# A change to a kernel

A Trainium2 kernel in raw Bass. Each change is traced through the code before it is run; then its result is given, and at the end why.

## The inputs

From the reference program:

~~~python
kernel_name = 'mk_recurrent_d2_jaxref_r4_f5de78'
~~~

The reference program's inputs, by name, type and shape:

~~~text
L0_attn_x: float32 [8, 512, 256]
L0_attn_w_qkv: float32 [768, 256]
L0_attn_w_swiglu: float32 [512, 256]
L0_attn_w_out: float32 [256, 256]
L0_ffn_router_w1: float32 [256, 128]
L0_ffn_router_w2: float32 [128, 16]
L0_ffn_w1: float32 [16, 256, 512]
L0_ffn_w2: float32 [16, 256, 512]
L0_ffn_w3: float32 [16, 512, 256]
L1_attn_ln_scale: float32 [256]
L1_attn_ln_bias: float32 [256]
L1_attn_wq: float32 [256, 256]
L1_attn_wk: float32 [256, 256]
L1_attn_wv: float32 [256, 256]
L1_ffn_Wr: float32 [256, 8]
L1_ffn_rb: float32 [8]
L1_ffn_W1: float32 [8, 256, 512]
L1_ffn_W2: float32 [8, 512, 256]
L1_ffn_W3: float32 [8, 256, 512]
L1_ffn_Ws1: float32 [256, 512]
L1_ffn_Ws2: float32 [512, 256]
L1_ffn_Ws3: float32 [256, 512]
~~~

## The kernel

This version passes the check below. Parts that the changes do not touch are left out, as marked.

~~~python
import numpy as np
import concourse.bass as bass
from concourse import mybir
from contextlib import ExitStack
F32 = mybir.dt.float32
F32R = mybir.dt.float32r
I32 = mybir.dt.int32
U32 = mybir.dt.uint32
ALU = mybir.AluOpType
ACT = mybir.ActivationFunctionType
AX = mybir.AxisListType
P = 128
NB, S, D = 8, 512, 256
NTOK = NB * S
T = S // P
# ... lines 16 to 23 left out
NH, HD = 16, 16
QH = 4
NQ = NH // QH
ROW = D + 2
LN_EPS, LN1_EPS, RMS_EPS, CUM_EPS = 1e-5, 1e-6, 1.1920929e-07, 1e-6
def at(ap, i):
    names = "abcdef"[: len(ap.shape) - 1]
    inner = " ".join(names[1:])
    return ap[bass.ds(i, 1)].rearrange(f"o {names[0]} {inner} -> (o {names[0]}) {inner}")
# ... lines 33 to 38 left out
class Steps:
    def __init__(self, eng, sem, per_turn, turn):
        self.eng, self.sem, self.per_turn, self.base, self.n = eng, sem, per_turn, turn * per_turn, 0
# ... lines 42 to 44 left out
    def wait(self, back=0):
# ... lines 46 to 51 left out
    def sb(self, name, shape, dt=F32):
        return self.ctx.enter_context(self.nc.sbuf_tensor(self.tag + name, list(shape), dt))
    def banks(self, n):
        return [self.ctx.enter_context(self.nc.psum_tensor(f"{self.tag}bank{i}", [P, 512], F32)) for i in range(n)]
    def sem(self, name):
        return self.ctx.enter_context(self.nc.semaphore(self.tag + name))
def product3(nc, out, a, b, pairs, first=True, last=True):
# ... lines 59 to 70 left out
def layer0_mixer(nc, R, k, x_b, xn_b, s0_b, f_b, xs_g, none_rows, wqkv_d, wsw_d, wout_d, rw1_d, rw2_d):
    sb, sem = R.sb, R.sem
# ... lines 73 to 79 left out
    scale, r2 = sb("scale", [P, T, 2]), sb("r2", [P, T])
# ... lines 81 to 84 left out
    B = R.banks(8)
# ... lines 86 to 99 left out
    with nc.Block() as block:
# ... lines 101 to 111 left out
            def turn(n, c):
                if n is not None:
                    sp.wait_ge(xn_done, n)
                    sp.dma_start(x[:], at(x_b, n)).then_inc(x_in, 16)
                if c is None:
                    load_weights()
                if c is not None:
                    sp.wait_ge(xn_out, (c + 1) * 16)
                    sp.wait_ge(s0_done, c)
                    sp.dma_start(xres[:], at(xn_b, c)).then_inc(xres_in, 16)
                    zero(c)
                if n is not None:
                    sp.wait_ge(xn_done, n + 1)
                    sp.dma_start(at(xn_b, n), xn[:]).then_inc(xn_out, 16)
                if c is not None:
                    sp.wait_ge(s0_done, c + 1)
                    sp.dma_start(at(s0_b, c), s0[:]).then_inc(s0_out, 16)
# ... lines 129 to 133 left out
        def _(pe):
            def turn(n, c):
# ... lines 136 to 143 left out
                if c is not None:
                    for t in range(T):
# ... lines 146 to 155 left out
                        if t:
                            before = wkv[:, 0, :] if t == 1 else sums[:, t - 2, :]
# ... lines 158 to 210 left out
        def _(act):
            def turn(n, c):
# ... lines 213 to 237 left out
                if n is not None:
# ... lines 239 to 244 left out
                    for t in range(T):
                        nc.scalar.activation(eq[:, t, :], qkv[:, t, 0:D], ACT.Exp, scale=scale[:, t, 0:1]).then_inc(eq_done, 1)
            turns(act, turn)
        @block.gpsimd
        def _(pool):
            nc.gpsimd.memset(half[:], -0.5).then_inc(half_set, 1)
            pool.wait_ge(half_set, 1)
            def turn(n, c):
# ... lines 253 to 268 left out
                own.wait()
                own.step(nc.gpsimd.tensor_tensor(s[1][:, 0:T], s[0][:, 0:T], mv[:, :, 1], ALU.mult))
                own.wait()
                land(pool, k)
                own.step(nc.gpsimd.tensor_scalar(s[2][:, 0:T], s[1][:, 0:T], RMS_EPS, None, ALU.add))
                own.wait()
                pool.wait_ge(kv_done, T * n)
                own.step(nc.gpsimd.tensor_tensor(r2[:], s[2][:, 0:T], half[:, 0:T], ALU.pow))
                own.wait()
# ... lines 278 to 282 left out
                own.wait()
# ... lines 284 to 286 left out
                own.wait()
                land(pool, k)
                own.step(nc.gpsimd.tensor_scalar(s[6], s[5], RMS_EPS, None, ALU.add))
                own.wait()
                own.step(nc.gpsimd.tensor_tensor(s[7], s[6], half[:], ALU.pow))
                own.wait()
# ... lines 293 to 295 left out
                nc.gpsimd.tensor_tensor(scale[:, :, 1], z[:, :, 1], r2[:], ALU.mult).then_inc(scale_done, 1)
# ... lines 297 to 299 left out
        def _(dve):
            def turn(n, c):
                if n is not None:
# ... lines 303 to 306 left out
                    own.wait()
# ... lines 308 to 316 left out
                if c is not None:
                    own = Steps(dve, dve2, 3 * T, c)
                    for t in range(T):
# ... lines 320 to 323 left out
                        own.wait()
                        own.step(nc.vector.scalar_tensor_tensor(den[:, t % 2, :], bank[:, 0:D], CUM_EPS, tmp[:, t % 2, :], ALU.add, ALU.add))
                        own.wait()
                        own.step(nc.vector.reciprocal(rec[:, t % 2, :], den[:, t % 2, :]))
                        own.wait()
# ... lines 329 to 363 left out
def choose_tokens(nc, R, k):
    sb, sem = R.sb, R.sem
    BE = NB * E0
    assert BE == P and 2 * CAP == P
    prob, prob2, ex = sb("prob", [P, S]), sb("prob2", [P, S]), sb("ex", [P, S])
    neg_max, total, inv = sb("neg_max", [P, 1]), sb("total", [P, 1]), sb("inv", [P, 1])
    best, place = sb("best", [P, CAP]), sb("place", [P, CAP], U32)
    row0, row0f = sb("row0", [P, 1], I32), sb("row0f", [P, 1])
    rows, share = sb("rows", [P, 2, CAP]), sb("share", [P, 2, CAP])
    wsum, wsum2, winv = sb("wsum", [P, 1]), sb("wsum2", [P, 1]), sb("winv", [P, 1])
    B = R.banks(3)
    row0_done, lgT, exp_done, listed, listedT, own_sem, placed, nm = [sem(n) for n in ("row0_done", "lgT", "exp_done", "listed", "listedT", "dve", "placed", "nm")]
    with nc.Block() as block:
# ... lines 377 to 380 left out
        def _(pe):
# ... lines 382 to 386 left out
            nc.tensor.transpose(B[2][:, 0:P], share[:].rearrange("p a c -> p (a c)"), k.ident[:]).then_inc(listedT, 1)
        @block.scalar
        def _(act):
            act.wait_ge(nm, 1)
            nc.scalar.activation(ex[:], B[0][:], ACT.Exp, bias=neg_max[:], accum_out=total[:]).then_inc(exp_done, 1)
        @block.vector
        def _(dve):
# ... lines 394 to 396 left out
            own.wait()
            own.step(nc.vector.tensor_copy(row0f[:], row0[:]))
            dve.wait_ge(lgT, 1)
            nc.vector.tensor_reduce(neg_max[:], B[0][:], AX.X, ALU.max, negate=True).then_inc(nm, 1)
            dve.wait_ge(exp_done, 1)
            own.step(nc.vector.reciprocal(inv[:], total[:]))
            own.wait()
            own.step(nc.vector.tensor_scalar(prob[:], ex[:], inv[:], None, ALU.mult))
            own.wait()
            src, dst = prob, prob2
            for r in range(CAP // 8):
                eight = best[:, 8 * r:8 * r + 8]
                own.step(nc.vector.max(eight, src[:]))
                own.wait()
                own.step(nc.vector.max_index(place[:, 8 * r:8 * r + 8], eight, src[:]))
                own.step(nc.vector.match_replace(dst[:], eight, src[:], -1.0))
                own.wait()
                src, dst = dst, src
            own.step(nc.vector.tensor_reduce(wsum[:], best[:], AX.X, ALU.add))
            own.wait()
            own.step(nc.vector.tensor_scalar(wsum2[:], wsum[:], 1e-9, None, ALU.add))
            own.wait()
            own.step(nc.vector.reciprocal(winv[:], wsum2[:]))
            own.wait()
# ... lines 421 to 423 left out
            nc.vector.tensor_scalar(rows[:, 1, :], place[:], row0f[:], None, ALU.add).then_inc(listed, 1)
# ... lines 425 to 432 left out
def layer0_experts(nc, R, k, xn_rows, f_rows, w1_d, w2_d, w3_d):
    sb, sem = R.sb, R.sem
# ... lines 435 to 442 left out
    B = R.banks(8)
# ... lines 444 to 447 left out
        sem(n) for n in ("xT_ps", "x_hi", "x_lo", "w_hi", "w_lo", "up_ps", "sg_done", "h_done", "h_hi", "h_lo", "y_ps", "y_done")]
# ... lines 449 to 454 left out
    with nc.Block() as block:
        @block.sync
        def _(sp):
            def load(e):
                for buf, src in zip(raw, (w1_d, w2_d, w3_d)):
                    sp.dma_start(buf[:], at(src, e)).then_inc(w_in, 16)
# ... lines 461 to 472 left out
            def turn(e, j, u, last):
                if not last:
                    pool.wait_ge(xT_ps, e + 1)
                    fetch(e + 1)
                pool.wait_ge(f_out, 16 * ST * e)
                land(pool, k)
                nc.gpsimd.tensor_copy(slot_b[:], col(k.slot_row, e)).then_inc(slot_b_set, 1)
                pool.wait_ge(slot_b_set, e + 1)
                pool.wait_ge(y_done, e + 1)
                land(pool, k)
                for t in range(ST):
                    nc.gpsimd.indirect_dma_start(f_rows, bass.IndirectOffsetOnAxis(slot_b[:, t:t + 1], 0), y[:, t, :], None,
                                                 compute_op=ALU.add).then_inc(f_out, 16)
# ... lines 486 to 497 left out
            def turn(e, j, u, last):
                pe.wait_ge(w_lo, 3 * (e + 1))
                pe.wait_ge(x_lo, e + 1)
                for f in range(FC):
                    gate, value = B[2 + 2 * (f % 2)], B[3 + 2 * (f % 2)]
                    pe.wait_ge(h_done, FC * e + max(f - 1, 0))
                    for bank, w in ((gate, w1), (value, w2)):
                        ins = product3(nc, bank[:, 0:S], w[u], xT, [((slice(None), c, slice(f * P, (f + 1) * P)), (slice(None), c)) for c in range(DC)])
                    ins.then_inc(up_ps, 1)
                if not last:
                    transpose_x(e + 1)
                pe.wait_ge(y_done, e)
                for t in range(ST):
                    for f in range(FC):
                        if t == 0:
                            pe.wait_ge(h_lo, FC * e + f + 1)
                        ins = product3(nc, B[6 + t // 2][:, (t % 2) * D:(t % 2 + 1) * D], hT, w3[u],
                                       [((slice(None), f, slice(t * P, (t + 1) * P)), (slice(None), f))], f == 0, f == FC - 1)
                    if t % 2 or t == ST - 1:
                        ins.then_inc(y_ps, 1)
# ... lines 518 to 520 left out
        def _(act):
            def high_w(e, u):
                act.wait_ge(w_in, 3 * 16 * (e + 1))
                for src, w in zip(raw, (w1, w2, w3)):
                    nc.scalar.activation(w[u][0][:], src[:], ACT.Copy).then_inc(w_hi, 1)
            def high_x(e):
                act.wait_ge(xT_ps, e + 1)
                act.wait_ge(up_ps, FC * e)
                for c in range(DC):
                    nc.scalar.activation(xT[0][:, c, :], B[c][:, 0:S], ACT.Copy).then_inc(x_hi, 1)
            def high_h(e, f):
# ... lines 532 to 534 left out
                nc.scalar.activation(hT[0][:, f, :], h[:, f % 2, :], ACT.Copy).then_inc(h_hi, 1)
            def turn(e, j, u, last):
                for f in range(FC):
                    act.wait_ge(up_ps, FC * e + f + 1)
                    nc.scalar.activation(sg[:, f % 2, :], B[2 + 2 * (f % 2)][:, 0:S], ACT.Silu).then_inc(sg_done, 1)
                    if f:
                        high_h(e, f - 1)
                high_h(e, FC - 1)
                if not last:
                    high_x(e + 1)
                    high_w(e + 1, 1 - u)
# ... lines 546 to 549 left out
        def _(dve):
            def low_w(e, u):
                for i, (src, w) in enumerate(zip(raw, (w1, w2, w3))):
                    dve.wait_ge(w_hi, 3 * e + i + 1)
                    nc.vector.tensor_tensor(w[u][1][:], src[:], w[u][0][:].bitcast(F32), ALU.subtract).then_inc(w_lo, 1)
# ... lines 555 to 559 left out
            def low_h(e, f):
                dve.wait_ge(h_hi, FC * e + f + 1)
                nc.vector.tensor_tensor(hT[1][:, f, :], h[:, f % 2, :], hT[0][:, f, :].bitcast(F32), ALU.subtract).then_inc(h_lo, 1)
            def turn(e, j, u, last):
                for f in range(FC):
                    dve.wait_ge(sg_done, FC * e + f + 1)
                    if f >= 2:
                        dve.wait_ge(h_lo, FC * e + f - 1)
                    nc.vector.tensor_tensor(h[:, f % 2, :], B[3 + 2 * (f % 2)][:, 0:S], sg[:, f % 2, :], ALU.mult).then_inc(h_done, 1)
                    if f:
                        low_h(e, f - 1)
                low_h(e, FC - 1)
                if not last:
                    low_x(e + 1)
                    low_w(e + 1, 1 - u)
                dve.wait_ge(f_out, 16 * ST * e)
                for t in range(ST):
                    if t % 2 == 0:
                        dve.wait_ge(y_ps, YP * e + t // 2 + 1)
                    ins = nc.vector.tensor_scalar(y[:, t, :], B[6 + t // 2][:, (t % 2) * D:(t % 2 + 1) * D],
                                                  col(k.slot_share, e)[:, t:t + 1], None, ALU.mult)
                ins.then_inc(y_done, 1)
# ... lines 582 to 584 left out
def layer1_prepare(nc, R, k, x_b, s0_b, f0_b, xn_b, v_b, fs_b, qk_d, w):
    sb, sem = R.sb, R.sem
# ... lines 587 to 597 left out
    B = R.banks(8)
# ... lines 599 to 603 left out
        sem(n) for n in ("g_done", "sg0_done", "x1_done", "veps_done", "rstd_done", "ra_done", "xn_done", "xa_done", "xas_done", "xall_done", "tr_ps", "tr_sb",
                         "lg_ps", "lg_sb", "v_set", "v_ps", "v_sb", "qk_ps", "hi_done", "lo_done", "up_ps", "sg_done", "h_done", "y_ps",
                         "y_sb", "dve1", "pool1", "half_set")]
# ... lines 607 to 613 left out
    with nc.Block() as block:
        @block.sync
        def _(sp):
            loads = [(wq, w["wq"]), (wk, w["wk"]), (wv, w["wv"]), (wr, w["Wr"]), (ws1, w["Ws1"]), (ws3, w["Ws3"]), (ws2, w["Ws2"]),
                     (lnw, w["lnw"]), (lnb, w["lnb"]), (lnw_row, w["lnw_row"]), (lnb_row, w["lnb_row"])]
            def load_x(n):
                for buf, src in ((x, x_b), (s0, s0_b), (f0, f0_b)):
                    sp.dma_start(buf[:], at(src, n)).then_inc(x_in, 16)
# ... lines 622 to 626 left out
            def turn(n, c):
                if c is not None:
                    for i in range(2 * DC):
                        u = i % 2
                        sp.wait_ge(hi_done, 2 * DC * c + i + 1)
                        sp.dma_start(at(qk_d[i], c), hi[:, u, :].bitcast(F32)).then_inc(part_out[u], 16)
                        sp.wait_ge(lo_done, 2 * DC * c + i + 1)
                        sp.dma_start(at(qk_d[2 * DC + i], c), lo[:, u, :].bitcast(F32)).then_inc(part_out[u], 16)
                    sp.wait_ge(v_sb, T * (c + 1))
                    sp.dma_start(at(v_b, c), v[:].rearrange("p t h d -> p t (h d)")).then_inc(v_out, 16)
                if n is not None:
                    sp.wait_ge(xn_done, n + 1)
                    sp.dma_start(at(xn_b, n), xn[:]).then_inc(xn_out, 16)
                    if not (isinstance(n, int) and n == LAST):
                        load_x(n + 1)
                if c is not None:
                    sp.wait_ge(y_sb, 2 * (c + 1))
                    sp.dma_start(at(fs_b, c), fs[:]).then_inc(fs_out, 16)
# ... lines 645 to 649 left out
            sp.wait_ge(xn_out, 16 * NB)
            sp.wait_ge(v_out, 16 * NB)
            sp.wait_ge(fs_out, 16 * NB)
            for u in range(2):
                sp.wait_ge(part_out[u], 4 * 16 * NB)
# ... lines 655 to 712 left out
        def _(act):
            def turn(n, c):
                if c is not None:
                    for i in range(2 * DC):
                        act.wait_ge(qk_ps, 2 * DC * c + i + 1)
                        act.wait_ge(part_out[i % 2], 2 * 16 * (DC * c + i // 2))
                        nc.scalar.activation(hi[:, i % 2, :], B[2 + i][:], ACT.Copy).then_inc(hi_done, 1)
# ... lines 720 to 742 left out
        def _(pool):
            nc.gpsimd.memset(v[:, :, :, HD:2 * HD], 0.0).then_inc(v_set, 1)
            nc.gpsimd.memset(half[:], -0.5).then_inc(half_set, 1)
            pool.wait_ge(v_set, 1)
            nc.gpsimd.memset(v[:, :, :, HD:HD + 1], 1.0).then_inc(v_set, 1)
            pool.wait_ge(half_set, 1)
            def turn(n, c):
# ... lines 750 to 757 left out
                own.wait()
                own.step(nc.gpsimd.tensor_tensor(small[:, 1, :], small[:, 0, :], mv[:, :, 1], ALU.mult))
                own.wait()
                land(pool, k)
                own.step(nc.gpsimd.tensor_scalar(small[:, 2, :], small[:, 1, :], LN1_EPS, None, ALU.add))
                own.wait()
# ... lines 764 to 777 left out
        def _(dve):
            def turn(n, c):
                if c is not None:
                    dve.wait_ge(lg_ps, c + 1)
                    nc.vector.tensor_copy(k.logits1[:, bass.ds(c, 1)].rearrange("p o t e -> p (o t e)"), B[6][:, 0:T * E1]).then_inc(lg_sb, 1)
                    for i in range(2 * DC):
                        dve.wait_ge(hi_done, 2 * DC * c + i + 1)
                        nc.vector.tensor_tensor(lo[:, i % 2, :], B[2 + i][:], hi[:, i % 2, :].bitcast(F32), ALU.subtract).then_inc(lo_done, 1)
                    dve.wait_ge(v_out, 16 * c)
                    for t in range(T):
                        dve.wait_ge(v_ps, T * c + t + 1)
                        nc.vector.tensor_copy(v[:, t, :, 0:HD], B[7 - t % 2][:, 0:D].rearrange("p (h d) -> p h d", d=HD)).then_inc(v_sb, 1)
                if n is not None:
# ... lines 791 to 799 left out
                    own.wait()
# ... lines 801 to 810 left out
                if n is not None:
# ... lines 812 to 814 left out
                    for t in range(T):
                        ins = nc.vector.tensor_scalar(xn[:, t, :], x1[:, t, :], mv[:, t, 0:1], rstd[:, t:t + 1], ALU.subtract, ALU.mult)
# ... lines 817 to 826 left out
                    for i in range(2):
                        dve.wait_ge(y_ps, 2 * c + i + 1)
                        if i == 0:
                            dve.wait_ge(fs_out, 16 * c)
                        nc.vector.tensor_copy(flat(fs[:, 2 * i:2 * i + 2, :]), B[6 + i][:]).then_inc(y_sb, 1)
            dve.wait_ge(v_set, 2)
# ... lines 833 to 913 stand in the diff
                nc.gpsimd.tensor_copy(rows[:].bitcast(I32)[:, :, D], k.token[:].rearrange("p (b t) -> p b t", t=T)[:, bass.ds(b, 1)].rearrange("p o t -> p (o t)")).then_inc(slots_set, 1)
                for i in range(TOP):
                    nc.gpsimd.tensor_copy(rows[:, :, D + 1], k.weight[:, i, :].rearrange("p (b t) -> p b t", t=T)[:, bass.ds(b, 1)].rearrange("p o t -> p (o t)")).then_inc(weight_set, 1)
                    pool.wait_ge(weight_set, TOP * b + i + 1)
                    if i == 0:
                        pool.wait_ge(slots_set, 2 * (b + 1))
                        pool.wait_ge(rows_in, 16 * (b + 1))
                    land(pool, k)
                    for t in range(T):
                        nc.gpsimd.indirect_dma_start(xs_rows, bass.IndirectOffsetOnAxis(slots[:, i, t:t + 1], 0), rows[:, t, :], None).then_inc(rows_out, 16)
                    pool.wait_ge(rows_out, (TOP * b + i + 1) * T * 16)
# ... lines 925 to 1085 stand in the diff
    row, scaled, biased = sb("row", [P, E1]), sb("scaled", [P, NT, E1]), sb("biased", [P, NT, E1])
    best, place = sb("best", [P, NT, 8]), sb("place", [P, NT, 8], U32)
    number, numberf = sb("number", [P, E1], I32), sb("numberf", [P, E1])
    group, groupf = sb("group", [P, NG], I32), sb("groupf", [P, NG])
    chosen = sb("chosen", [P, NT, TOP])
    hot = [sb(f"hot{i}", [P, NT, E1]) for i in range(TOP)]
    tmp, both, strict = sb("tmp", [P, NT, E1]), sb("both", [P, NT, E1]), sb("strict", [P, P])
# ... lines 1093 to 1097 left out
    B = R.banks(2)
# ... lines 1099 to 1101 left out
    with nc.Block() as block:
# ... lines 1103 to 1106 left out
        def _(pool):
            nc.gpsimd.iota(number[:], pattern=[[1, E1]], base=0, channel_multiplier=0).then_inc(made, 1)
            nc.gpsimd.iota(group[:], pattern=[[1, NG]], base=0, channel_multiplier=0).then_inc(made, 1)
            nc.gpsimd.tensor_tensor(strict[:], k.upper[:], k.ident[:], ALU.subtract).then_inc(made, 1)
# ... lines 1111 to 1117 left out
        def _(act):
            act.wait_ge(exp_in, 1)
            nc.scalar.activation(ex[:], lg[:], ACT.Exp).then_inc(exp_done, 1)
        @block.vector
        def _(dve):
            own = Steps(dve, own_sem, 0, 0)
            def do(ins):
                own.step(ins)
                own.wait()
# ... lines 1127 to 1132 left out
            do(v.tensor_scalar(scaled[:], k.logits1[:].rearrange("p b t e -> p (b t) e"), float(D) ** -0.5, None, ALU.mult))
# ... lines 1134 to 1136 left out
            for n in range(NT):
                own.wait(NT - 1)
                own.step(v.max_index(place[:, n, :], best[:, n, :], biased[:, n, :]))
            own.wait()
# ... lines 1141 to 1143 left out
            own.wait()
            v.tensor_tensor(both[:], hot[0][:], hot[1][:], ALU.add).then_inc(counted, 1)
            for i in range(TOP):
                do(v.tensor_tensor(tmp[:], hot[i][:], scaled[:], ALU.mult))
                do(v.tensor_reduce(lg[:, i, :], tmp[:], AX.X, ALU.add))
            do(v.tensor_tensor(top[:], lg[:, 0, :], lg[:, 1, :], ALU.max))
            for i in range(TOP):
                ins = v.tensor_tensor(lg[:, i, :], lg[:, i, :], top[:], ALU.subtract)
# ... lines 1152 to 1165 left out
            do(v.tensor_scalar(cnt[:], src[:, NT - 1, :], float(GS - 1), None, ALU.add))
# ... lines 1167 to 1183 left out
def layer1_experts(nc, R, k, xs_g, f_rows, w1_d, w2_d, w3_d):
    sb, sem = R.sb, R.sem
# ... lines 1186 to 1192 left out
    B = R.banks(8)
# ... lines 1194 to 1197 left out
        sem(n) for n in ("xT_ps", "x_hi", "x_lo", "w_hi", "w_lo", "up_ps", "sg_done", "h_done", "h_hi", "h_lo", "y_ps", "y_done")]
# ... lines 1199 to 1207 left out
    with nc.Block() as block:
        @block.sync
        def _(sp):
            def load_weights(g):
                e = sp.value_load(k.owner[0:1, bass.ds(g, 1)], min_val=0, max_val=E1 - 1)
                for buf, src in zip(raw, (w3_d, w1_d, w2_d)):
                    sp.dma_start(buf[:], at(src, e)).then_inc(w_in, 16)
            sp.dma_start(xg[:], at(xs_g, 0)).then_inc(xg_in, 16)
            load_weights(0)
            def turn(g, j, u):
                if not is_last(g):
                    sp.wait_ge(xT_ps, g + 1)
                    sp.wait_ge(marks_set, g + 1)
                    sp.dma_start(xg[:], at(xs_g, g + 1)).then_inc(xg_in, 16)
                    sp.wait_ge(w_lo, 3 * (g + 1))
                    load_weights(g + 1)
# ... lines 1224 to 1231 left out
            def turn(g, j, u):
                pool.wait_ge(f_out, 16 * GT * g)
                if not is_last(g):
                    marks(g + 1, 1 - u)
                pool.wait_ge(marks_set, g + 1)
                pool.wait_ge(y_done, g + 1)
                land(pool, k)
                for t in range(GT):
                    nc.gpsimd.indirect_dma_start(f_rows, bass.IndirectOffsetOnAxis(token[u][:, t:t + 1], 0), y[:, t, :], None,
                                                 compute_op=ALU.add).then_inc(f_out, 16)
# ... lines 1242 to 1253 left out
            def turn(g, j, u):
                pe.wait_ge(w_lo, 3 * (g + 1))
                pe.wait_ge(x_lo, g + 1)
                for f in range(FC):
                    gate, value = B[2 + 2 * (f % 2)], B[3 + 2 * (f % 2)]
                    pe.wait_ge(h_done, FC * g + max(f - 1, 0))
                    for bank, w in ((gate, w3), (value, w1)):
                        ins = product3(nc, bank[:, 0:GS], w[u], xT, [((slice(None), c, slice(f * P, (f + 1) * P)), (slice(None), c)) for c in range(DC)])
                    ins.then_inc(up_ps, 1)
                if not is_last(g):
                    transpose_x(g + 1)
                pe.wait_ge(y_done, g)
                for t in range(GT):
                    for f in range(FC):
                        if t == 0:
                            pe.wait_ge(h_lo, FC * g + f + 1)
                        ins = product3(nc, B[6 + t // 2][:, (t % 2) * D:(t % 2 + 1) * D], hT, w2[u],
                                       [((slice(None), f, slice(t * P, (t + 1) * P)), (slice(None), f))], f == 0, f == FC - 1)
                    if t % 2 or t == GT - 1:
                        ins.then_inc(y_ps, 1)
# ... lines 1274 to 1276 left out
        def _(act):
            def high_w(g, u):
                act.wait_ge(w_in, 3 * 16 * (g + 1))
                for src, w in zip(raw, (w3, w1, w2)):
                    nc.scalar.activation(w[u][0][:], src[:], ACT.Copy).then_inc(w_hi, 1)
            def high_x(g):
                act.wait_ge(xT_ps, g + 1)
                act.wait_ge(up_ps, FC * g)
                for c in range(DC):
                    nc.scalar.activation(xT[0][:, c, :], B[c][:, 0:GS], ACT.Copy).then_inc(x_hi, 1)
            def high_h(g, f):
# ... lines 1288 to 1290 left out
                nc.scalar.activation(hT[0][:, f, :], h[:, f % 2, :], ACT.Copy).then_inc(h_hi, 1)
            def turn(g, j, u):
                for f in range(FC):
                    act.wait_ge(up_ps, FC * g + f + 1)
                    nc.scalar.activation(sg[:, f % 2, :], B[2 + 2 * (f % 2)][:, 0:GS], ACT.Silu).then_inc(sg_done, 1)
                    if f:
                        high_h(g, f - 1)
                high_h(g, FC - 1)
                if not is_last(g):
                    high_x(g + 1)
                    high_w(g + 1, 1 - u)
# ... lines 1302 to 1305 left out
        def _(dve):
            def low_w(g, u):
                for i, (src, w) in enumerate(zip(raw, (w3, w1, w2))):
                    dve.wait_ge(w_hi, 3 * g + i + 1)
                    nc.vector.tensor_tensor(w[u][1][:], src[:], w[u][0][:].bitcast(F32), ALU.subtract).then_inc(w_lo, 1)
# ... lines 1311 to 1315 left out
            def low_h(g, f):
                dve.wait_ge(h_hi, FC * g + f + 1)
                nc.vector.tensor_tensor(hT[1][:, f, :], h[:, f % 2, :], hT[0][:, f, :].bitcast(F32), ALU.subtract).then_inc(h_lo, 1)
            def turn(g, j, u):
                for f in range(FC):
                    dve.wait_ge(sg_done, FC * g + f + 1)
                    if f >= 2:
                        dve.wait_ge(h_lo, FC * g + f - 1)
                    nc.vector.tensor_tensor(h[:, f % 2, :], B[3 + 2 * (f % 2)][:, 0:GS], sg[:, f % 2, :], ALU.mult).then_inc(h_done, 1)
                    if f:
                        low_h(g, f - 1)
                low_h(g, FC - 1)
                if not is_last(g):
                    low_x(g + 1)
                    low_w(g + 1, 1 - u)
                dve.wait_ge(f_out, 16 * GT * g)
                dve.wait_ge(marks_set, g + 1)
                for t in range(GT):
                    if t % 2 == 0:
                        dve.wait_ge(y_ps, YP * g + t // 2 + 1)
                    ins = nc.vector.tensor_scalar(y[:, t, :], B[6 + t // 2][:, (t % 2) * D:(t % 2 + 1) * D], weight[u][:, t:t + 1], None, ALU.mult)
                ins.then_inc(y_done, 1)
# ... lines 1338 to 1340 left out
def finish(nc, R, k, fs_b, at_b, out_b):
    sb, sem = R.sb, R.sem
# ... lines 1343 to 1350 left out
    with nc.Block() as block:
        @block.sync
        def _(sp):
            for u in range(2):
                sp.dma_start(fs[u][:], at(fs_b, u)).then_inc(in_[u], 16)
                sp.dma_start(ao[u][:], at(at_b, u)).then_inc(in_[u], 16)
            def turn(b, u, more):
                sp.wait_ge(y_done, b + 1)
                sp.dma_start(at(out_b, b), y[u][:]).then_inc(y_out[u], 16)
                if more:
                    sp.dma_start(fs[u][:], at(fs_b, b + 2)).then_inc(in_[u], 16)
                    sp.dma_start(ao[u][:], at(at_b, b + 2)).then_inc(in_[u], 16)
# ... lines 1363 to 1367 left out
            for u in range(2):
                sp.wait_ge(y_out[u], 16 * NB // 2)
        @block.scalar
        def _(act):
            with act.Fori(0, NB // 2) as j:
# ... lines 1373 to 1377 left out
        def _(dve):
            with dve.Fori(0, NB // 2) as j:
# ... lines 1380 to 1391 left out
def constants(nc, R, k):
    k.ident, k.ones, k.upper = R.sb("ident", [P, P]), R.sb("ones", [P, P]), R.sb("upper", [P, P])
# ... lines 1394 to 1396 left out
    k.logits = R.sb("logits", [P, T, NB, E0])
    k.slot_row, k.slot_share = R.sb("slot_row", [P, E0, NB * CAP // P], U32), R.sb("slot_share", [P, E0, NB * CAP // P])
    k.x1_all, k.xa_all = [R.sb(n, [P, NB, T, D]) for n in ("x1_all", "xa_all")]
    k.weight, k.slot1, k.owner = R.sb("weight", [P, TOP, NT]), R.sb("slot1", [P, NB, TOP, T], U32), R.sb("owner", [P, NG], I32)
    k.logits1 = R.sb("logits1", [P, NB, T, E1])
    k.made = made = R.sem("made")
    with nc.Block() as block:
        @block.gpsimd
        def _(pool):
            nc.gpsimd.memset(k.zeros[:], 0.0).then_inc(made, 1)
            nc.gpsimd.memset(k.ones[:], 1.0).then_inc(made, 1)
            nc.gpsimd.memset(k.ident[:], 0.0).then_inc(made, 1)
            pool.wait_ge(made, 3)
            nc.gpsimd.affine_select(out=k.ident[:], in_=k.ident[:], compare_op=ALU.not_equal, fill=1.0,
# ... lines 1411 to 1418 left out
def build(nc, a, out, phases=9):
# ... lines 1420 to 1427 left out
    fs1, at1 = scratch("fs1", [NTOK + S, D]), scratch("at1", [NTOK, D])
    xn1, v1 = scratch("xn1", [NTOK, D]), scratch("v1", [NTOK, NH * 2 * HD])
# ... lines 1430 to 1432 left out
    with ExitStack() as whole:
        constants(nc, Room(nc, whole, "c_"), k)
        with ExitStack() as ctx:
            layer0_mixer(nc, Room(nc, ctx, "m0_"), k, tiled(x), tiled(xn0), tiled(s0), tiled(f0), tiled(xs), at(tiled(fs1), NB), chunked(a["w_qkv"]), chunked(a["w_swiglu"]),
# ... lines 1437 to 1447 left out
        weights = {n: chunked(a[n]) for n in ("wq", "wk", "wv", "Wr", "Ws1", "Ws3", "Ws2")}
        weights.update(lnw=lnw.rearrange("(c p) -> p c", p=P), lnb=lnb.rearrange("(c p) -> p c", p=P),
                       lnw_row=lnw.partition_broadcast(P), lnb_row=lnb.partition_broadcast(P))
        with ExitStack() as ctx:
            layer1_prepare(nc, Room(nc, ctx, "p1_"), k, tiled(x), tiled(s0), tiled(f0), tiled(xn1), tiled(v1), tiled(fs1[0:NTOK]),
                           [qk1[i].rearrange("p (b s) -> b p s", s=S) for i in range(4 * DC)], weights)
# ... lines 1454 to 1460 stand in the diff
        with ExitStack() as ctx:
            layer1_route(nc, Room(nc, ctx, "r1_"), k, a["rb"].partition_broadcast(P))
        with ExitStack() as ctx:
            layer1_attention(nc, Room(nc, ctx, "a1_"), k, qk_v, v_v, o_v, tiled(xn1), xs)
        if phases < 5:
            return
# ... lines 1467 to 1479 left out
def kernel(**inputs):
# ... lines 1481 to 1485 left out
    out = nc.dram_tensor("out", (NB, S, D), F32, kind="ExternalOutput").ap()
# ... lines 1487 to 1489 left out
~~~

## The check

Each version is built for the chip and then run in the instruction-level simulator with its race detector on. The run must end, and the outputs must be finite and agree with the reference within bounds. A version can fail by a data race, a semaphore race, a deadlock, NaN or inf, wrong values, a read of memory that it has not written, or a refusal by the build. The simulator fills memory that was never written with NaN and refuses most reads of bytes that still belong to an earlier tile.

## Change 1, to the kernel above

~~~diff
--- before.py
+++ after.py
@@ -833,81 +833,66 @@
             turns(dve, turn)
 def layer1_attention(nc, R, k, qk_v, v_v, o_v, xn_b, xs_rows):
     sb, sem = R.sb, R.sem
-    R4, M0 = 4 * HD, 96
-    KR = M0 + 2
-    qa = [sb(f"qa{i}", [P, QH, S], F32R) for i in range(NQ)]
-    ka = [sb(f"ka{i}", [P, QH, S], F32R) for i in range(NQ)]
+    HALF, K1 = 64, 3 * HD
+    KR = K1 + 2
+    G, NU = NB * NQ, 8
+    qa = [sb(f"qa{i}", [P, 2, S], F32R) for i in range(NQ)]
+    ka = [sb(f"ka{i}", [P, 2, S], F32R) for i in range(NQ)]
     va = [sb(f"va{i}", [P, T, QH * 2 * HD]) for i in range(NQ)]
-    prob = [sb(f"prob{i}", [P, QH, 2, S]) for i in range(2)]
+    prob = [sb(f"prob{i}", [P, QH, S]) for i in range(T)]
     neg_max = sb("neg_max", [P, 2, QH * T])
     mh, ml = sb("mh", [QH * T, P], F32R), sb("ml", [QH * T, P], F32R)
     oT, den, o = sb("oT", [P, S]), sb("den", [P, T * QH]), sb("o", [P, T, QH, HD])
     rows, slots = sb("rows", [P, T, ROW]), sb("slots", [P, TOP, T], U32)
     rows_in, rows_out, slots_set, weight_set = sem("rows_in"), sem("rows_out"), sem("slots_set"), sem("weight_set")
     B = R.banks(8)
+    MB, SB, OB, TB = B[0:3], B[3:6], B[6], B[7]
     q_in = [sem(f"q_in{i}") for i in range(NQ)]
     m_in = [sem(f"m_in{i}") for i in range(NQ)]
-    q_set, k_set, p1_ps, mx_done, mT_ps, mh_done, ml_done, s_ps, p_done, pv_ps, oT_sb, oT_ps, den_done, o_done, o_out = [
-        sem(n) for n in ("q_set", "k_set", "p1_ps", "mx_done", "mT_ps", "mh_done", "ml_done", "s_ps", "p_done", "pv_ps", "oT_sb", "oT_ps",
+    k_set, p1_ps, mx_done, mT_ps, mh_done, ml_done, s_ps, p_done, pv_ps, oT_sb, oT_ps, den_done, o_done, o_out = [
+        sem(n) for n in ("k_set", "p1_ps", "mx_done", "mT_ps", "mh_done", "ml_done", "s_ps", "p_done", "pv_ps", "oT_sb", "oT_ps",
                          "den_done", "o_done", "o_out")]
-    NU = 8
-    def batches(eng, first, turn, last):
-        first()
-        for q in range(NQ):
-            turn(0, q, True)
-        with eng.Fori(1, NB - 1) as b:
-            for q in range(NQ):
-                turn(b, q, True)
-        for q in range(NQ):
-            turn(NB - 1, q, False)
-        last()
-    def before(b, q):
-        if q:
-            return b, q - 1
-        return None if isinstance(b, int) and b == 0 else (b - 1, NQ - 1)
-    def ahead(b, q, d, more):
-        if q + d < NQ:
-            return b, q + d
-        return (b + 1, q + d - NQ) if more else None
+    def side(s):
+        return HALF * s
     with nc.Block() as block:
         @block.sync
         def _(sp):
-            def load(b, q):
-                for r in range(4):
-                    sp.dma_start(qa[q][r * HD:(r + 1) * HD].bitcast(F32), at(qk_v[r // 2][0][q], b)).then_inc(q_in[q], 16)
-                    sp.dma_start(ka[q][r * HD:(r + 1) * HD].bitcast(F32), at(qk_v[r % 2][1][q], b)).then_inc(q_in[q], 16)
-                sp.dma_start(va[q][:], at(v_v[q], b)).then_inc(q_in[q], 16)
-            def max_rows(b, q):
-                g = b * NQ + q
+            def load(g):
+                b, q = divmod(g, NQ)
+                for s in range(2):
+                    for r, l in enumerate((0, 0, 1)):
+                        sp.dma_start(qa[q][side(s) + r * HD:side(s) + (r + 1) * HD].bitcast(F32), qk_v[l][0][q][s][b]).then_inc(q_in[q], 16)
+                    for r, l in enumerate((0, 1, 0)):
+                        sp.dma_start(ka[q][side(s) + r * HD:side(s) + (r + 1) * HD].bitcast(F32), qk_v[l][1][q][s][b]).then_inc(q_in[q], 16)
+                sp.dma_start(va[q][:], v_v[q][b]).then_inc(q_in[q], 16)
+            def max_rows(g):
+                q = g % NQ
                 sp.wait_ge(mh_done, g + 1)
-                sp.dma_start(qa[q][M0:M0 + 1].bitcast(F32), mh[:].bitcast(F32)).then_inc(m_in[q], 16)
+                for s in range(2):
+                    sp.dma_start(qa[q][side(s) + K1:side(s) + K1 + 1].bitcast(F32), mh[8 * s:8 * s + 8].bitcast(F32)).then_inc(m_in[q], 16)
                 sp.wait_ge(ml_done, g + 1)
-                sp.dma_start(qa[q][M0 + 1:M0 + 2].bitcast(F32), ml[:].bitcast(F32)).then_inc(m_in[q], 16)
-            def first():
-                for q in range(NQ):
-                    load(0, q)
-                max_rows(0, 0)
-            def store(b, q):
-                sp.wait_ge(o_done, b * NQ + q + 1)
+                for s in range(2):
+                    sp.dma_start(qa[q][side(s) + K1 + 1:side(s) + KR].bitcast(F32), ml[8 * s:8 * s + 8].bitcast(F32)).then_inc(m_in[q], 16)
+            def store(g):
+                sp.wait_ge(o_done, g + 1)
                 with nc.allow_non_contiguous_dma(reason="four heads of each row"):
-                    sp.dma_start(at(o_v[q], b), o[:].rearrange("p t h d -> p t (h d)")).then_inc(o_out, 16)
-            def turn(b, q, more):
-                one, prev = ahead(b, q, 1, more), before(b, q)
-                if prev and (more or q == 0):
-                    sp.wait_ge(pv_ps, 2 * (prev[0] * NQ + prev[1] + 1))
-                    load(prev[0] + 1, prev[1])
-                if one:
-                    max_rows(*one)
-                if prev:
-                    store(*prev)
-            batches(sp, first, turn, lambda: store(NB - 1, NQ - 1))
-            sp.wait_ge(o_out, 16 * NB * NQ)
+                    sp.dma_start(o_v[g % NQ][g // NQ], o[:].rearrange("p t h d -> p t (h d)")).then_inc(o_out, 16)
+            sp.wait_ge(k_set, 1)
+            for g in range(NQ):
+                load(g)
+            max_rows(0)
+            for g in range(G):
+                if g and g - 1 + NQ < G:
+                    sp.wait_ge(pv_ps, 2 * g)
+                    load(g - 1 + NQ)
+                if g + 1 < G:
+                    max_rows(g + 1)
+                if g:
+                    store(g - 1)
+            store(G - 1)
+            sp.wait_ge(o_out, 16 * G)
         @block.gpsimd
         def _(pool):
-            for i in range(NQ):
-                ins = nc.gpsimd.memset(qa[i][R4:M0].bitcast(F32), 0.0)
-            ins.then_inc(q_set, 1)
-            pool.wait_ge(q_set, 1)
             with pool.Fori(0, NB) as b:
                 pool.dma_start(rows[:, :, 0:D], at(xn_b, b)).then_inc(rows_in, 16)
                 nc.gpsimd.tensor_copy(slots[:], col(k.slot1, b)).then_inc(slots_set, 1)
@@ -925,161 +910,142 @@
                     land(pool, k)
         @block.tensor
         def _(pe):
-            def scores1(g, q, h, t, wait):
-                s = g * QH * T + h * T + t
-                if wait:
-                    pe.wait_ge(mx_done, s - 1)
-                nc.tensor.matmul(B[t % 2][:], qa[q][0:M0, h, t * P:(t + 1) * P], ka[q][0:M0, h, :], start=True, stop=True).then_inc(p1_ps, 1)
-            def half1(b, q, second, i):
-                g = b * NQ + q
-                if not second and i == 0:
-                    pe.wait_ge(q_in[q], 9 * 16 * (b + 1))
-                h = (2 if second else 0) + i // 2
-                for t in (2 * (i % 2), 2 * (i % 2) + 1):
-                    scores1(g, q, h, t, not (isinstance(g, int) and g == 0 and h == 0 and t < 2))
-            def transpose_max(b, q):
-                g = b * NQ + q
-                pe.wait_ge(mx_done, QH * T * (g + 1))
-                if not (isinstance(g, int) and g < 2):
-                    pe.wait_ge(o_done, g - 2)
-                nc.tensor.transpose(B[7][0:QH * T, 0:P], neg_max[:, q % 2, :], k.ident[:]).then_inc(mT_ps, 1)
-            def weigh(b, q, jp):
-                g = b * NQ + q
+            def maxima(g, m):
+                q, (p, t) = g % NQ, divmod(m, T)
+                if g == 0 and m == 0:
+                    pe.wait_ge(k_set, 1)
+                if m == 0:
+                    pe.wait_ge(q_in[q], 13 * 16 * (g // NQ + 1))
+                c = 2 * (NU * g + m)
+                if c >= 2:
+                    pe.wait_ge(mx_done, c - 1)
+                for s in range(2):
+                    rows = slice(side(s), side(s) + K1)
+                    nc.tensor.matmul(MB[(c + s) % 3][:], qa[q][rows, p, t * P:(t + 1) * P], ka[q][rows, p, :], start=True, stop=True).then_inc(p1_ps, 1)
+            def scores(g, u):
+                q, (j, p) = g % NQ, divmod(u, 2)
+                if u == 0:
+                    pe.wait_ge(m_in[q], 4 * 16 * (g // NQ + 1))
+                c = 2 * (NU * g + u)
+                if c >= 2:
+                    pe.wait_ge(p_done, c - 1)
+                for s in range(2):
+                    rows = slice(side(s), side(s) + KR)
+                    nc.tensor.matmul(SB[(c + s) % 3][:], ka[q][rows, p, j * P:(j + 1) * P], qa[q][rows, p, :], start=True, stop=True).then_inc(s_ps, 1)
+            def weigh(g, jp):
                 if jp == 0:
                     pe.wait_ge(oT_sb, g)
-                pe.wait_ge(p_done, NU * g + 4 * (jp + 1))
-                for jj in range(2):
-                    j = 2 * jp + jj
+                pe.wait_ge(p_done, 2 * NU * g + 8 * (jp + 1))
+                for j in (2 * jp, 2 * jp + 1):
                     for h in range(QH):
                         rows = slice(32 * h, 32 * h + 32)
-                        ins = nc.tensor.matmul(B[6][rows, :], va[q][:, j, rows], prob[jp][:, h, jj, :], start=j == 0, stop=j == T - 1,
+                        ins = nc.tensor.matmul(OB[rows, :], va[g % NQ][:, j, rows], prob[j][:, h, :], start=j == 0, stop=j == T - 1,
                                                tile_position=(0, 32 * h))
                 ins.then_inc(pv_ps, 1)
-            def transpose_o(b, q, one):
-                g = b * NQ + q
+            def transpose_max(g):
+                pe.wait_ge(mx_done, 2 * NU * (g + 1))
+                if g >= 3:
+                    pe.wait_ge(o_done, g - 2)
+                nc.tensor.transpose(TB[0:QH * T, 0:P], neg_max[:, g % 2, :], k.ident[:]).then_inc(mT_ps, 1)
+            def transpose_o(g):
                 pe.wait_ge(oT_sb, g + 1)
-                if one:
-                    pe.wait_ge(ml_done, g + 3)
-                else:
+                pe.wait_ge(ml_done, min(g + 3, G))
+                if g >= G - 2:
                     pe.wait_ge(o_done, g)
                 for t in range(T):
-                    ins = nc.tensor.transpose(B[7][:, t * P:(t + 1) * P], oT[:, t * P:(t + 1) * P], k.ident[:])
+                    ins = nc.tensor.transpose(TB[:, t * P:(t + 1) * P], oT[:, t * P:(t + 1) * P], k.ident[:])
                 ins.then_inc(oT_ps, 1)
-            def first():
-                pe.wait_ge(q_set, 1)
-                pe.wait_ge(k_set, 1)
-                for i in range(4):
-                    half1(0, 0, False, i)
-                for i in range(4):
-                    half1(0, 0, True, i)
-                transpose_max(0, 0)
-                for i in range(4):
-                    half1(0, 1, False, i)
-            def turn(b, q, more):
-                g = b * NQ + q
-                one, two, prev = ahead(b, q, 1, more), ahead(b, q, 2, more), before(b, q)
-                pe.wait_ge(m_in[q], 2 * 16 * (b + 1))
+            for m in range(NU):
+                maxima(0, m)
+            transpose_max(0)
+            for m in range(4):
+                maxima(1, m)
+            for g in range(G):
                 for u in range(NU):
-                    jp, h = u // QH, u % QH
-                    if prev or u > 1:
-                        pe.wait_ge(p_done, NU * g + u - 1)
-                    for jj in range(2):
-                        j = 2 * jp + jj
-                        ins = nc.tensor.matmul(B[2 + 2 * (u % 2) + jj][:], ka[q][0:KR, h, j * P:(j + 1) * P], qa[q][0:KR, h, :], start=True, stop=True)
-                    ins.then_inc(s_ps, 1)
-                    if u < 4 and one:
-                        half1(*one, True, u)
-                    if u >= 4 and two:
-                        half1(*two, False, u - 4)
-                    if u == 1 and prev:
-                        weigh(*prev, 1)
-                    if u == 4 and one:
-                        transpose_max(*one)
+                    scores(g, u)
+                    if u < 4 and g + 1 < G:
+                        maxima(g + 1, 4 + u)
+                    if u >= 4 and g + 2 < G:
+                        maxima(g + 2, u - 4)
+                    if u == 1 and g:
+                        weigh(g - 1, 1)
+                    if u == 4 and g + 1 < G:
+                        transpose_max(g + 1)
                     if u == 5:
-                        weigh(b, q, 0)
-                        if prev:
-                            transpose_o(*prev, one)
-            def last():
-                weigh(NB - 1, NQ - 1, 1)
-                transpose_o(NB - 1, NQ - 1, None)
-            batches(pe, first, turn, last)
+                        weigh(g, 0)
+                        if g:
+                            transpose_o(g - 1)
+            weigh(G - 1, 1)
+            transpose_o(G - 1)
         @block.scalar
         def _(act):
-            def copy_o(b, q):
-                g = b * NQ + q
+            def copy_o(g):
                 act.wait_ge(pv_ps, 2 * (g + 1))
                 act.wait_ge(oT_ps, g)
-                nc.scalar.activation(oT[:], B[6][:], ACT.Copy).then_inc(oT_sb, 1)
-            def turn(b, q, more):
-                g = b * NQ + q
-                prev = before(b, q)
+                nc.scalar.activation(oT[:], OB[:], ACT.Copy).then_inc(oT_sb, 1)
+            for g in range(G):
                 for u in range(NU):
-                    jp, h = u // QH, u % QH
-                    act.wait_ge(s_ps, NU * g + u + 1)
-                    if h == 0 and prev:
-                        act.wait_ge(pv_ps, 2 * g + jp - 1)
-                    for jj in range(2):
-                        ins = nc.scalar.activation(prob[jp][:, h, jj, :], B[2 + 2 * (u % 2) + jj][:], ACT.Exp, scale=float(D) ** -0.5)
-                    ins.then_inc(p_done, 1)
-                    if u == 3 and prev:
-                        copy_o(*prev)
-            batches(act, lambda: None, turn, lambda: copy_o(NB - 1, NQ - 1))
+                    j, p = divmod(u, 2)
+                    c = 2 * (NU * g + u)
+                    if g and u % 4 == 0:
+                        act.wait_ge(pv_ps, 2 * (g - 1) + u // 4 + 1)
+                    for s in range(2):
+                        act.wait_ge(s_ps, c + s + 1)
+                        nc.scalar.activation(prob[j][:, 2 * p + s, :], SB[(c + s) % 3][:], ACT.Exp, scale=float(D) ** -0.5).then_inc(p_done, 1)
+                    if u == 3 and g:
+                        copy_o(g - 1)
+            copy_o(G - 1)
         @block.vector
         def _(dve):
             for i in range(NQ):
-                nc.vector.memset(ka[i][R4:M0].bitcast(F32), 0.0)
-                ins = nc.vector.memset(ka[i][M0:KR].bitcast(F32), 1.0)
+                for s in range(2):
+                    ins = nc.vector.memset(ka[i][side(s) + 32:side(s) + 64].bitcast(F32), 1.0)
             ins.then_inc(k_set, 1)
-            def maxima(b, q, second, i):
-                g = b * NQ + q
-                h = (2 if second else 0) + i // 2
-                for t in (2 * (i % 2), 2 * (i % 2) + 1):
-                    s = g * QH * T + h * T + t
-                    dve.wait_ge(p1_ps, s + 1)
-                    nc.vector.tensor_reduce(neg_max[:, q % 2, h * T + t:h * T + t + 1], B[t % 2][:], AX.X, ALU.max, negate=True).then_inc(mx_done, 1)
-            def split_max(b, q):
-                g = b * NQ + q
+            def maxima(g, m):
+                p, t = divmod(m, T)
+                c = 2 * (NU * g + m)
+                if m == 0 and g >= 2:
+                    dve.wait_ge(mT_ps, g - 1)
+                for s in range(2):
+                    at_ = 8 * s + T * p + t
+                    dve.wait_ge(p1_ps, c + s + 1)
+                    nc.vector.tensor_reduce(neg_max[:, g % 2, at_:at_ + 1], MB[(c + s) % 3][:], AX.X, ALU.max, negate=True).then_inc(mx_done, 1)
+            def split_max(g):
                 dve.wait_ge(mT_ps, g + 1)
-                if not (isinstance(g, int) and g == 0):
-                    pb = (b, q - 1) if q else (b - 1, NQ - 1)
-                    dve.wait_ge(m_in[pb[1]], 2 * 16 * (pb[0] + 1))
-                nc.vector.tensor_copy(mh[:], B[7][0:QH * T, 0:P]).then_inc(mh_done, 1)
+                if g:
+                    dve.wait_ge(m_in[(g - 1) % NQ], 4 * 16 * ((g - 1) // NQ + 1))
+                nc.vector.tensor_copy(mh[:], TB[0:QH * T, 0:P]).then_inc(mh_done, 1)
                 dve.wait_ge(mh_done, g + 1)
-                nc.vector.tensor_tensor(ml[:], B[7][0:QH * T, 0:P], mh[:].bitcast(F32), ALU.subtract).then_inc(ml_done, 1)
-            def first():
-                for i in range(4):
-                    maxima(0, 0, False, i)
-                for i in range(4):
-                    maxima(0, 0, True, i)
-                split_max(0, 0)
-                for i in range(4):
-                    maxima(0, 1, False, i)
-            def divide(b, q):
-                g = b * NQ + q
+                nc.vector.tensor_tensor(ml[:], TB[0:QH * T, 0:P], mh[:].bitcast(F32), ALU.subtract).then_inc(ml_done, 1)
+            def divide(g):
                 dve.wait_ge(oT_ps, g + 1)
-                v = B[7][:].rearrange("p (t h d) -> p (t h) d", t=T, h=QH)
+                v = TB[:].rearrange("p (t h d) -> p (t h) d", t=T, h=QH)
                 nc.vector.reciprocal(den[:], v[:, :, HD]).then_inc(den_done, 1)
                 dve.wait_ge(den_done, g + 1)
                 dve.wait_ge(o_out, 16 * g)
                 nc.vector.tensor_tensor(o[:].rearrange("p t h d -> p (t h) d"), v[:, :, 0:HD],
                                         den[:].unsqueeze(2).broadcast_to([P, T * QH, HD]), ALU.mult).then_inc(o_done, 1)
-            def turn(b, q, more):
-                one, two, prev = ahead(b, q, 1, more), ahead(b, q, 2, more), before(b, q)
-                if one:
-                    for i in range(4):
-                        maxima(*one, True, i)
-                if two:
-                    maxima(*two, False, 0)
-                if one:
-                    split_max(*one)
-                if two:
-                    maxima(*two, False, 1)
-                if prev:
-                    divide(*prev)
-                if two:
-                    maxima(*two, False, 2)
-                    maxima(*two, False, 3)
-            batches(dve, first, turn, lambda: divide(NB - 1, NQ - 1))
+            for m in range(NU):
+                maxima(0, m)
+            split_max(0)
+            for m in range(4):
+                maxima(1, m)
+            for g in range(G):
+                if g + 1 < G:
+                    for m in range(4, NU):
+                        maxima(g + 1, m)
+                if g + 2 < G:
+                    maxima(g + 2, 0)
+                if g + 1 < G:
+                    split_max(g + 1)
+                if g + 2 < G:
+                    maxima(g + 2, 1)
+                if g:
+                    divide(g - 1)
+                if g + 2 < G:
+                    maxima(g + 2, 2)
+                    maxima(g + 2, 3)
+            divide(G - 1)
 def layer1_route(nc, R, k, rb_row):
     sb, sem = R.sb, R.sem
     assert TOP == 2
@@ -1454,7 +1420,7 @@
         if phases < 4:
             return
         parts = qk1.rearrange("(l a c) p n -> l a (c p) n", l=2, a=2)
-        qk_v = [[[parts[l, i, q * QH * HD:(q + 1) * QH * HD].rearrange("(h d) (b s) -> b d h s", d=HD, s=S) for q in range(NQ)]
+        qk_v = [[[[parts[l, i, q * QH * HD:(q + 1) * QH * HD].rearrange("(p s d) (b n) -> s b d p n", s=2, d=HD, n=S)[s] for s in range(2)] for q in range(NQ)]
                  for i in range(2)] for l in range(2)]
         v_v = [tiled(v1[:, q * QH * 2 * HD:(q + 1) * QH * 2 * HD]) for q in range(NQ)]
         o_v = [tiled(at1[:, q * QH * HD:(q + 1) * QH * HD]) for q in range(NQ)]
~~~

### Trace

**1. Diff hunks in order.**
- Setup: `HALF=64`, `K1=48`, `KR=50`. `qa`/`ka` become [P,2,S], `prob` becomes four [P,4,S], and banks are named `MB`=B0-2, `SB`=B3-5, `OB`=B6, `TB`=B7. `q_set` and the batch helpers go.
- Sync: 13 loads per group, four max-row DMAs, groups unrolled to `G`=32, and an initial `k_set` wait.
- Pool: the zero memset of `qa` and its wait go.
- PE: K=48 and K=50 matmuls from partitions 0 and 64, rotating over three banks.
- Scalar: one `p_done` per exp.
- Vector: `ka` rows 32-63 and 96-127 set to 1.0, new `neg_max` columns, new wait on `mT_ps`.
- build: `qk_v` gains an index `s`.

**2. Shapes of the loads.** Is `qk_v[l][0][q][s][b]` a [16,2,512] source? The slice has 64 rows, and `"(p s d) (b n) -> s b d p n"` with s=2, d=16, n=512 leaves p=2, b=8. Indexing s and b leaves d,p,n. The destination `qa[q][side+16r : side+16r+16]` is [16,2,512]. Local head is 2p+s. `v_v[q][b]` takes the leading index that `at` took, leaving [P,T,128]; `o_v` leaves [P,T,64]. The space total drops: `qa` and `ka` halve (16 KiB each in all), and `prob` stays at 4·4·2048 B = 32 KiB.

**3. Arithmetic.** Rows of `qa` are hi, hi, lo; rows of `ka` are hi, lo, hi. The sum is hh + hl + lh. Only lo·lo is dropped, a product of two rounding remainders. In `scores`, K=50 adds rows 48 and 49: `qa` has mh and ml, `ka` should have 1.0.

**4. Who writes every row read?** `memset(ka[i][side(s)+32:side(s)+64], 1.0)` starts at partitions 32 and 96, 32 rows each. The DMA r=2 then rewrites rows 32-47. Can a late memset overwrite loaded data? Sync has `sp.wait_ge(k_set, 1)` before any load, and the increment is on the last memset of an engine whose queue is strict FIFO. PE waits on `k_set` as well. Rows 50-63 and 114-127 are never read, so removing the zero memset of `qa` exposes nothing: the maxima read 0-47 and 64-111, all loaded.

**5. Max rows.** Column `at_ = 8s+4p+t` is written; transposed, row 8s+4p+t holds 128 queries. `mh[8s:8s+8]` is 8·128 = 1024 elements in order p,t,x, and the destination [1,2,512] wants p, then t·128+x. These agree. All 16 columns are hit: s=0 gives 0-7, s=1 gives 8-15. Row 48 gets mh and row 49 gets ml (`side+K1+1 : side+KR`).

**6. Semaphore totals.** `q_in`: 3+3 per side, twice, plus `va` = 13, matching `13 * 16`. `m_in`: 4 per group, matching `4 * 16`. Could increments of group g+4 meet the wait of g? `load(g+4)` waits `pv_ps >= 2(g+1)`, after PE consumed group g. `max_rows(g+4)` runs in iteration g+3, after `pv_ps >= 2(g+3)`, so it is later than `scores(g)` too. In iterations 29 and 30 there is no load wait, but `max_rows(30)` and `(31)` need groups 26 and 27, and iteration 28 waited for 56, covering group 27.

**7. Three-bank rotation.** Pair c writes banks c%3 and (c+1)%3, last used by indices c-3 and c-2. `mx_done >= c-1` means 0..c-2 are reduced. For c=2: banks 2 and 0, wait 1, index 0 done; index 1 may still be read in bank 1, untouched. For c=16: banks 1 and 2, previous users 13 and 14, wait 15. PE and vector run indices in one order (group 0 m0-7, group 1 m0-3, then 4-7, group 2 m0-3), so the count names the right item. `scores` and `p_done` follow the same rule on B3-5. The Trainium skill, on PSUM, warns that different row tiles writing one bank collide. The two sides of a pair always take different banks, and a bank's next writer follows the consumer of the former one.

**8. Row tile legality.** Row starts are 0 and 64, with 48 or 50 rows, inside the 64-row halves; the skill's tensor-engine page wants starts matching 0/32/64/96. No explicit `tile_position` is given, so it depends on the builder inferring it from the operand. That code is not printed. lhsT and rhs share the start partition, and both are F32R. The output has 128 partitions from 0.

**9. `prob` and `OB`.** `scores` u gives j=u//2, p=u%2; act writes `prob[j][:, 2p+s]`. At u=0 it waits `pv_ps >= 2(g-1)+1`, so `weigh(g-1,0)` has read prob 0,1; at u=4 it waits 2g, freeing prob 2,3. `weigh(g,0)` waits `p_done >= 16g+8`, the j=0,1 items; `weigh(g,1)` waits 16g+16. Its restart of `OB` waits `oT_sb >= g`. The column slice `va[.., 32h]` matches head h=2p+s.

**10. `TB`.** PE order in turn g is `transpose_max(g+1)` at u=4, then `transpose_o(g-1)` at u=5. `transpose_max(g)` follows `transpose_o(g-3)`, whose reader ends at `o_done` g-2: waited from g=3. `transpose_o(g)` follows `transpose_max(g+2)`, whose reader ends at `ml_done` g+3: waited. For g=30: min(33,32)=32 and `o_done >= 30`, which covers divide(29). For g=31: `o_done >= 31`.

**11. `neg_max`, `mh`, `oT`, `o`.** Could maxima(2) overwrite columns that transpose_max(0) is reading? `dve.wait_ge(mT_ps, g - 1)` with g=2 is 1. `split_max(g)` waits all four DMAs of g-1 by `m_in`. `copy_o(g)` waits `oT_ps >= g`. `divide(g)` waits `o_out >= 16g`, one store in flight at a time.

**12. Deadlock walk.** Turn 0: the prologue needs `q_in[0]`, `q_in[1]`, both issued after `k_set`, which depends on nothing. `scores(0,0)` needs `max_rows(0)`, which needs `split_max(0)`, ahead of maxima(1) on vector, after `transpose_max(0)`. PE then issues maxima(1,0), c=16, waiting 15: all from group 0. Middle turn g: `maxima(g+2,0)` needs `load(g+2)`, issued in sync iteration g-1 after `pv_ps >= 2(g-1)`, which is `weigh(g-2,1)` in PE turn g-1 at u=1; sync's earlier `store(g-3)` needs `divide(g-3)` from turn g-2. `maxima(g+2,1)` at u=5 needs only the first reduction of m=0, which vector does before `split_max(g+1)`. `divide(g-1)` needs `transpose_o(g-1)` in the same u=5, needing `ml_done` g+2, already reachable. `copy_o(g-1)` after act u=3 needs `weigh(g-1,1)` at PE u=1 and precedes `weigh(g,0)` at u=5. Last: `weigh(31,1)`, copy, `transpose_o(31)`, divide, store. No cycle.

**13. Names.** Local `rows` in the PE functions is a slice inside those functions only; pool keeps the buffer. `first`, `before`, `ahead` and `q_set` have no remaining printed user in this function.

**14. Weighing.** No race, miscount or layout mismatch was found. The riskiest new access is the bank reuse after three indices, closed by `pe.wait_ge(mx_done, c - 1)` and `pe.wait_ge(p_done, c - 1)`. The remaining doubt is how the builder takes the K=48 and K=50 operands at partition 64. The forecast is a pass.

Verdict before the run: it passes the check (chance of passing: 86 in 100).

### Result

The version passed the check. It also gave the right result on a Trainium2 chip.

## Why change 1 passed

A near version deadlocked:

~~~text
DeadlockException: Deadlock detected!
simulate(): machine quiescent with 21 timeline(s) still parked — deadlock:
  core 0 I-3236: parked on SemWait { wait: SyncWait { sync_type: semaphore, id: 221, ant_name: Some("a1_mh_done"), wait_mode: sem_ge_imm, wait_value: Some(3), wait_reg: None }, receive_overhead_ns: 0 }
  core 0 I-4096: parked on SemWait { wait: SyncWait { sync_type: semaphore, id: 229, ant_name: Some("a1_o_done"), wait_mode: sem_ge_imm, wait_value: Some(1), wait_reg: None }, receive_overhead_ns: 29 }
[cut]
~~~

From that version to this one:

~~~diff
--- before.py
+++ after.py
@@ -945,11 +945,11 @@
             def transpose_max(g):
                 pe.wait_ge(mx_done, 2 * NU * (g + 1))
-                if g >= 2:
-                    pe.wait_ge(o_done, g - 1)
+                if g >= 3:
+                    pe.wait_ge(o_done, g - 2)
                 nc.tensor.transpose(TB[0:QH * T, 0:P], neg_max[:, g % 2, :], k.ident[:]).then_inc(mT_ps, 1)
             def transpose_o(g):
                 pe.wait_ge(oT_sb, g + 1)
                 pe.wait_ge(ml_done, min(g + 3, G))
-                if g == G - 1:
+                if g >= G - 2:
                     pe.wait_ge(o_done, g)
                 for t in range(T):
~~~

`TB` is shared by `transpose_max` and `transpose_o`, so each transpose must wait for the last reader without waiting for work queued behind it. PE issues `transpose_max(g + 1)` at `u == 4` and `transpose_o(g - 1)` at `u == 5`. The last `o` reader before `transpose_max(g)` is therefore `divide(g-3)`, which brings `o_done` to g-2. The line `pe.wait_ge(o_done, g - 2)`, from g=3 on, asks for exactly that.

The near version asked for g-1. In turn 1, `transpose_max(2)` then waits for `o_done` 1, which comes from `divide(0)`. That needs `transpose_o(0)`, which stands behind the waiting instruction on PE. The message shows a wait for `a1_o_done` at 1. It also shows `a1_mh_done` at 3, which matches `max_rows(2)`; the message does not name the engines, so that assignment is likely. The cycle itself follows from the code's order.

The looser wait still protects `transpose_o(g)` up to g=29, because `transpose_max(g+2)` ahead of it waited for `o_done` g. For g=30 no such transpose exists: `transpose_max(31)` asks only for 29, while `divide(29)` brings 30. The widened `if g >= G - 2:` supplies that wait. Using g-2 with the old `g == G - 1` condition is not run.

The trace in hindsight. The forecast was right. Step 10 decided most of it: it finds `divide(g-3)` as the last reader before `transpose_max(g)` and the explicit wait at g=30. Step 12 leaves a gap: it calls `ml_done` g+2 "already reachable" without testing the `o_done` wait of `transpose_max(g+1)`. That wait is g-1, met by `divide(g-2)` in vector turn g-1, whose `transpose_o(g-2)` stood in PE turn g-1; so the conclusion holds. Step 14 ranks the three-bank reuse as riskiest, while the near version failed on the `TB` wait. Step 8 rested on unprinted builder behaviour for K=48 and K=50 at partition 64; the check and the chip run settle that these operands are accepted and give the right result here.

To carry over. When two producers on one in-order engine share a PSUM bank, take each reuse wait from the last reader in issue order, check that its producer stands earlier in that queue, and recheck the final trips where one producer stops.
